# A change to a kernel

A Trainium2 kernel in raw Bass. Each change is traced through the code before it is run; then its result is given, and at the end why.

## The inputs

The reference program's inputs, by name, type and shape:

~~~text
x: float32 [6250, 128]
src: int32 [100000]
dst: int32 [100000]
edge_attr_32: float32 [100000, 32]
L0_gnn_l0_W0: float32 [128, 128]
L0_gnn_l0_b0: float32 [128]
L0_gnn_l0_W1: float32 [128, 128]
L0_gnn_l0_b1: float32 [128]
L0_gnn_l0_mbn_g: float32 [128]
L0_gnn_l0_mbn_b: float32 [128]
L0_gnn_l0_bn_g: float32 [128]
L0_gnn_l0_bn_b: float32 [128]
L0_gnn_l1_W0: float32 [128, 128]
L0_gnn_l1_b0: float32 [128]
L0_gnn_l1_W1: float32 [128, 128]
L0_gnn_l1_b1: float32 [128]
L0_gnn_l1_mbn_g: float32 [128]
L0_gnn_l1_mbn_b: float32 [128]
L0_gnn_l1_bn_g: float32 [128]
L0_gnn_l1_bn_b: float32 [128]
L1_gnn_W_self: float32 [4, 128, 128]
L1_gnn_W_neigh: float32 [4, 128, 128]
L1_gnn_bias: float32 [4, 128]
L2_gnn_W_message: float32 [128, 160]
L2_gnn_W_node: float32 [128, 128]
L2_gnn_W1: float32 [128, 256]
L2_gnn_b1: float32 [128]
L2_gnn_ln1_g: float32 [128]
L2_gnn_ln1_b: float32 [128]
L2_gnn_W2: float32 [128, 128]
L2_gnn_b2: float32 [128]
L2_gnn_ln2_g: float32 [128]
L2_gnn_ln2_b: float32 [128]
L2_gnn_ln_g: float32 [128]
L2_gnn_ln_b: float32 [128]
L3_gnn_W1: float32 [128, 128]
L3_gnn_b1: float32 [128]
L3_gnn_W2: float32 [128, 128]
L3_gnn_b2: float32 [128]
~~~

## The kernel

This version passes the check below. Parts that the changes do not touch are left out, as marked.

~~~python
from contextlib import ExitStack
import concourse.bass as bass
from concourse import mybir
F32 = mybir.dt.float32
F16 = mybir.dt.float16
BF16 = mybir.dt.bfloat16
F8 = mybir.dt.float8e4
I32 = mybir.dt.int32
ALU = mybir.AluOpType
ACT = mybir.ActivationFunctionType
AX = mybir.AxisListType.X
AXY = mybir.AxisListType.XY
P = 128
D = 128
# ... lines 15 to 20 left out
US = 7
NP = NS * SRC_W
STRIP = US * SRC_W
NU = NP // STRIP
# ... lines 25 to 56 left out
GB0 = (NU - 1) * US
# ... lines 58 to 61 left out
NGH = GU * US
# ... lines 63 to 70 left out
    def at(self, value):
        return self.base + value
# ... lines 73 to 76 left out
def chunk_pairs(eng, body):
    with eng.Fori(0, NCH // 2) as q:
        for b in range(2):
            body(q * 2 + b, b)
class Core:
# ... lines 82 to 88 left out
    def sem(self, name, fresh=False):
        if name not in self.sems and self.spare and not fresh:
            self.sems[name] = self.spare.pop()
        elif name not in self.sems:
            self.sems[name] = Sem(self.ctx.enter_context(self.nc.semaphore(name + self.path)))
        return self.sems[name]
# ... lines 95 to 148 left out
def first_stage(k, x, src, dst, small):
    nc = k.nc
    NCHK = NSUP // 2
    with ExitStack() as own:
# ... lines 153 to 174 left out
        rows = sb("rows_w", [P, NROW, COLS], I32)
# ... lines 176 to 193 left out
        turned = [ps(f"turned{i}", [P, 1024], BF16) for i in range(4)]
# ... lines 195 to 214 left out
        def fetch(i):
            return [n for n, (a, b) in enumerate(NFETCH) if a <= i < b][0]
        with nc.Block() as block:
            @block.sync
            def _(sp):
# ... lines 220 to 240 left out
                for i, (a, b) in enumerate(XQ):
# ... lines 242 to 276 left out
            def _(dve):
# ... lines 278 to 354 left out
                for n, (a, b) in enumerate(NFETCH):
# ... lines 356 to 393 left out
            def _(pe):
                T = nc.tensor
                def turn_x(g):
                    if 4 * g in [a for a, b in XQ]:
                        i = [a for a, b in XQ].index(4 * g)
# ... lines 399 to 411 left out
                for g in range(2):
                    for i in range(4):
                        mm = T.transpose(turned[0][:, (4 * g + i) * P:(4 * g + i) * P + NCHK],
                                         cloc[:, g, i, :], k.idb[0:NCHK, 0:NCHK])
                mm.then_inc(loc_T.h, 1)
                for n, (g0, g1) in enumerate(WHALF):
                    for kind in (1, 0):
# ... lines 419 to 422 left out
                        for g in range(g0, g1):
                            mm = T.transpose(turned[(m + 1) % 4][:, (g - g0) * P:(g - g0 + 1) * P],
# ... lines 425 to 430 left out
            def _(act):
                A = nc.scalar
                for i, (a, b) in enumerate(XQ):
# ... lines 434 to 486 left out
                for g in range(2):
                    for i in range(4):
                        ins = A.activation(
                            k.edge_loc[:, g * NCHK:(g + 1) * NCHK, i, :],
                            turned[0][:, (4 * g + i) * P:(4 * g + i) * P + NCHK].unsqueeze(2
                                ).to_broadcast([P, NCHK, 2]), ACT.Copy)
                ins.then_inc(loc_out.h, 1)
                def lists(m):
# ... lines 495 to 497 left out
                    return (to[:, g0 * P:g1 * P, :], turned[(m + 1) % 4][:, 0:(g1 - g0) * P].unsqueeze(2
# ... lines 499 to 512 left out
def build_tables(k):
    nc = k.nc
    with ExitStack() as own:
# ... lines 516 to 528 left out
        excess = sb("excess_g", [P, US], F32)
# ... lines 530 to 534 left out
        stored = [k.sem("stored0"), k.sem("stored1")]
# ... lines 536 to 539 left out
        with nc.Block() as block:
            @block.sync
            def _(sp):
# ... lines 543 to 547 left out
                for s in range(NU):
                    for u0, u1 in ((0, SU),) if s < NU - 1 else ((0, SU // 2), (SU // 2, SU)):
                        sp.wait_ge(moved.h, moved.at((2 * s + (1 if u1 < SU else 2)) * NQUAD))
                        sp.sem_inc(turn_sp.h, 1)
                        sp.dma_start(k.table[:, :, s * SU + u0:s * SU + u1].rearrange("b l u -> l b u"),
                                     units[:, s % 2, :, u0:u1]).then_inc(stored[s % 2].h, 16)
# ... lines 554 to 559 left out
                for b in range(2):
                    sp.wait_ge(stored[b].h, stored[b].at(16 * ((NU + 1 - b) // 2 + 1 - b)))
# ... lines 562 to 567 left out
            def _(dve):
# ... lines 569 to 602 left out
                mine, after = (blocks[:, GB0 % 4 + i:GB0 % 4 + i + US] for i in range(2))
# ... lines 604 to 615 left out
            def _(act):
                A = nc.scalar
                for h in range(NHALF):
                    b = h // 2 % 2
                    if h % 2 == 0 and h >= 4:
                        act.wait_ge(stored[b].h, stored[b].at(h // 4 * 16))
# ... lines 622 to 671 left out
def prepare(k, tbuf):
# ... lines 673 to 679 left out
    jobs = [(k.raw[:, i, :], k.W[name]) for i, name in enumerate(k.turned) if name in k.W]
    jobs.append((k.rows[:, :], k.vectors[:, 0:nv]))
    crossed = [(k.raw[:, k.turned.index("msg"), :], k.W["cross"]), (k.raw_e[:, :], k.W["cross_e"][0:3 * DE])]
# ... lines 683 to 685 left out
    with ExitStack() as own:
# ... lines 687 to 695 left out
        with nc.Block() as block:
# ... lines 697 to 705 left out
            def _(pe):
# ... lines 707 to 709 left out
                for i, (raw, to) in enumerate(jobs):
# ... lines 711 to 715 left out
                for i, (raw, to) in enumerate(crossed):
# ... lines 717 to 726 left out
            def _(act):
                act.dma_start(deg[:, 0, :], k.degrees.rearrange("(p c) -> p c", c=P)).then_inc(deg_in.h, 16)
                for i, (raw, to) in enumerate(jobs):
                    act.wait_ge(w_T.h, w_T.at(i + 1))
                    nc.scalar.activation(to, k.bank[i % 4][:, 0:raw.shape[0]], ACT.Copy).then_inc(w_out.h, 1)
                for i, (raw, to) in enumerate(crossed):
# ... lines 733 to 780 left out
def small_loads(k, w):
    straight = [("a0", w["L0_gnn_l0_W0"]), ("a1", w["L0_gnn_l0_W1"]), ("b0", w["L0_gnn_l1_W0"]),
                ("b1", w["L0_gnn_l1_W1"]), ("g0", w["L3_gnn_W1"]), ("g1", w["L3_gnn_W2"])]
    straight += [(f"self{i}", w["L1_gnn_W_self"][i]) for i in range(4)]
    straight += [(f"neigh{i}", w["L1_gnn_W_neigh"][i]) for i in range(4)]
    turned = [("msg", w["L2_gnn_W_message"][:, 0:D]), ("node", w["L2_gnn_W_node"]),
              ("up_h", w["L2_gnn_W1"][:, 0:D]), ("up_m", w["L2_gnn_W1"][:, D:2 * D]), ("down", w["L2_gnn_W2"])]
    vectors = []
    for i in range(2):
        vectors += [w[f"L0_gnn_l{i}_{n}"] for n in ("b0", "mbn_g", "mbn_b", "b1", "bn_g", "bn_b")]
    vectors += [w["L1_gnn_bias"][i] for i in range(4)]
    vectors += [w[f"L2_gnn_{n}"] for n in ("b1", "ln1_g", "ln1_b", "b2", "ln2_g", "ln2_b", "ln_g", "ln_b")]
    vectors += [w["L3_gnn_b1"], w["L3_gnn_b2"]]
    k.turned = [name for name, _ in turned]
    k.nv = len(vectors)
    k.W = {name: k.weights[:, i, :] for i, (name, _) in enumerate(straight + turned)}
    n = len(straight) + len(turned)
# ... lines 798 to 800 left out
    loads = [(k.raw[:, i, :], a, w_in) for i, (_, a) in enumerate(turned)]
# ... lines 802 to 805 left out
    loads += [(k.rows[i:i + 1, :], a.rearrange("(a f) -> a f", a=1), v_in) for i, a in enumerate(vectors)]
# ... lines 807 to 815 left out
    def at(c):
        return slice(c * CH, (c + 1) * CH)
# ... lines 818 to 930 left out
def product(k, terms, dst, func, bias, stats=False, tbuf=None, group=0, sums=False, lists=False):
    nc = k.nc
    summed, moved = k.sem("summed"), k.sem("moved")
    with nc.Block() as block:
# ... lines 935 to 941 left out
        if lists:
            @block.gpsimd
            def _(pool):
# ... lines 945 to 947 left out
                for n in range(US):
# ... lines 949 to 952 left out
        def _(pe):
            def body(c, b):
                pe.wait_ge(moved.h, moved.at(c + 1))
                for i, (w, v) in enumerate(terms):
# ... lines 957 to 995 left out
        @block.scalar
        def _(act):
            act.wait_ge(stat.h, stat.at(1))
            nc.scalar.activation(mv[:, 2:3], mv[:, 1:2], ACT.Sqrt, bias=k.eps[:, 0:1]).then_inc(bn_root.h, 1)
            with act.Fori(0, NU) as s:
                act.wait_ge(bn_scaled.h, bn_scaled.at(s + 1))
                at = cols(s, STRIP)
                nc.scalar.activation(v[:, at], v[:, at], ACT.Relu, bias=shift)
    k.advance(bn_stat=3, bn_root=1, bn_scaled=NU)
NBUF = 7
RING = 5
PIECES = [(t, lo, hi) for t in (0, 1, 2, 3, NU - 1, 4, 5) for lo, hi in ((0, 4), (4, US))]
NSG = -(-NS // 4)
TILES = [(0, 4), (4, 8), (8, 12), (12, 16), (16, 19), (19, 22), (22, NT)]
NSLOT = 8
TSIZE = NSLOT * TU
def table_buffer(k, over_src=False, groups=2):
    return k.nc.sbuf_tensor(f"tbuf{k.next()}", [P, k.ring * 4 * SU if over_src else groups * 4 * TU], F16)
def load_piece(k, sp, tbuf, s, i, slot=None):
    t, lo, hi = PIECES[i]
    slot = i % NBUF if slot is None else slot
    at = slot * 4 * SU
    sp.dma_start(tbuf[:, at:at + (hi - lo) * SU].rearrange("p (b u) -> p b u", u=SU),
                 k.table[t * US + lo:t * US + hi, :, bass.ds(s * SU, SU)].rearrange("b l u -> l b u")
                 ).then_inc(k.sem(f"table_in{slot}").h, 16)
def width(g):
    return min(4, NS - 4 * g)
def load_turned(k, sp, tbuf, g, h, n=4):
    for b in range(n):
        slot = h * 4 + b
        sp.dma_start_transpose(
            tbuf[:, slot * TU:(slot + 1) * TU].rearrange("p (j l) -> p j l", l=P),
            k.table[bass.ds(g * 4 + b, 1), :, :].rearrange("a l u -> (a l) u")
            ).then_inc(k.sem(f"table_in{slot}").h, 16)
def turned_view(tbuf, h, n):
    return tbuf[:, h * 4 * TU:(h + 1) * 4 * TU].bitcast(F8).rearrange(
        "p (b j l t) -> p b j l t", b=4, l=P, t=2)[:, 0:n]
def turned_done(k, groups=2):
    for h in range(groups):
        for b in range(4):
            k.sem(f"table_in{h * 4 + b}").base += 16 * len([g for g in range(h, NSG, groups) if b < width(g)])
def split_and_pool(k, v, at, dst, factor, weight=None, own=None, load_factor=True, layer=None, keep=False):
    with table_buffer(k, True) as tbuf:
# ... lines 1039 to 1047 stand in the diff
    turned, hi_ok, lo_ok = k.sem("turned"), k.sem("hi_ok"), k.sem("lo_ok")
    scale = k.scales[:, 0, at:at + 1]
    ng = -(-nb // 4)
    def nodes(j):
        return P if over_src or j < XFULL else LASTT
    def nodes_at(j):
        if over_src:
            return slice(j * P, (j + 1) * P)
        return slice(j // 2 * PAIR + j % 2, min(NP, (j // 2 + 1) * PAIR), 2)
    with nc.Block() as block:
        @block.sync
        def _(sp):
            if over_src:
                for i in range(k.ring):
                    load_piece(k, sp, tbuf, 0, i)
            if keep:
                sp.dma_start(k.h_kept, v[:, :]).then_inc(k.sem("v_kept").h, 16)
            for a, b in ROW_STORES if store else ():
                sp.wait_ge(lo_ok.h, lo_ok.at(b))
                store_rows(k, sp, k.hs, 0, 4 * a, min(4 * b, NS))
        @block.vector
        def _(dve):
            V = nc.vector
            if own is not None:
                V.tensor_scalar(k.own_scaled[:, :], own, scale, None, ALU.mult)
            for g in range(ng):
                w, rows = min(4, nb - 4 * g), nodes(4 * g)
                dve.wait_ge(hi_ok.h, hi_ok.at(g + 1))
                V.scalar_tensor_tensor(k.hs[0:rows, 4 * g:4 * g + w, 1, :],
                                       k.bank[g % 4][0:rows, 0:w * P].rearrange("p (a f) -> p a f", f=P), scale[0:rows],
                                       k.hs[0:rows, 4 * g:4 * g + w, 0, :], ALU.mult, ALU.subtract
                                       ).then_inc(lo_ok.h, 1)
        @block.scalar
        def _(act):
            for g in range(ng):
                w, rows = min(4, nb - 4 * g), nodes(4 * g)
                act.wait_ge(turned.h, turned.at(g + 1))
                nc.scalar.activation(k.hs[0:rows, 4 * g:4 * g + w, 0, :],
                                     k.bank[g % 4][0:rows, 0:w * P].rearrange("p (a f) -> p a f", f=P), ACT.Copy,
                                     scale=scale[0:rows]).then_inc(hi_ok.h, 1)
        @block.tensor
        def _(pe):
            for g in range(ng):
# ... lines 1091 to 1100 left out
                mm.then_inc(turned.h, 1)
    k.advance(turned=ng, hi_ok=ng, lo_ok=ng)
def pool_neighbours(k, dst, factor, own, tbuf, load_factor, v, layer, at_scale, keep=False):
    nc = k.nc
    NH = len(PIECES)
    assert NH % NBUF == 0
# ... lines 1107 to 1112 left out
    with nc.Block() as block:
        @block.sync
        def _(sp):
            def piece(s, i):
                sp.wait_ge(used.h, used.at(s * NH + i + 1))
                sp.sem_inc(turn.h, 1)
                load_piece(k, sp, tbuf, s, i)
            for i in range(NBUF, NH):
                piece(0, i)
            with sp.Fori(1, NU) as s:
                for i in range(NH):
                    piece(s, i)
        @block.tensor
        def _(pe):
# ... lines 1127 to 1133 left out
            def strip(s):
                for i, (t, lo, hi) in enumerate(PIECES):
                    b = i % NBUF
                    pe.wait_ge(a_in[b].h, a_in[b].at(s * (16 * NH // NBUF) + 16 * (i // NBUF + 1)))
                    pe.sem_inc(turn_pe.h, 1)
                    counts = tbuf[:, b * 4 * SU:(b + 1) * 4 * SU].bitcast(F8)
                    for h in range(2):
# ... lines 1141 to 1146 left out
                        for r in range(lo, hi):
                            kb = t * US + r
                            for part in range(2):
                                mm = nc.tensor.matmul(
# ... lines 1151 to 1153 left out
                                    stop=(i == NH - 1 and r == hi - 1 and part == 1))
                        if h == 1:
                            mm.then_inc(used.h, 1)
                        elif i == NH - 1:
# ... lines 1158 to 1176 left out
        def _(dve):
# ... lines 1178 to 1186 left out
            with dve.Fori(0, NU) as s:
                for h in range(2):
                    if h == 0:
                        dve.wait_ge(acc_full.h, acc_full.at(s + 1))
                    else:
                        dve.wait_ge(used.h, used.at(s * NH + NH + NBUF))
# ... lines 1193 to 1202 left out
    for b in range(NBUF):
        a_in[b].base += 16 * NU * NH // NBUF
    k.advance(table_used=NU * NH + NBUF, acc_full=NU, acc_read=2 * NU + 2)
# ... lines 1206 to 1313 left out
def pool_with_features(k, dst, tbuf, ea):
    nc = k.nc
    NEA = 3 * DE + 1
    with ExitStack() as own:
# ... lines 1318 to 1341 left out
        with nc.Block() as block:
# ... lines 1343 to 1434 left out
            def _(act):
# ... lines 1436 to 1447 left out
                def piece(n):
# ... lines 1449 to 1468 left out
                for h in range(NHALF):
                    piece(2 * h)
                    if h:
                        read(h - 1, 1 - h % 2)
                    piece(2 * h + 1)
# ... lines 1474 to 1484 left out
def overflow(k, table, gather_at, scatter_at, width, values=None, dst=None, factor=False,
# ... lines 1486 to 1492 left out
    with ExitStack() as ctx:
# ... lines 1494 to 1502 left out
        rows = sb("rows_g", [P, width], F32)
# ... lines 1504 to 1518 left out
        with nc.Block() as block:
            @block.sync
            def _(sp):
# ... lines 1522 to 1540 left out
                for n, (to, at) in enumerate(rebuild or ()):
# ... lines 1542 to 1570 left out
            def _(dve):
# ... lines 1572 to 1606 left out
                for b in range(NS):
# ... lines 1608 to 1615 left out
                    elif own is not None:
# ... lines 1617 to 1675 left out
def elu_stage(k, sums, bias, dst, out=None):
# ... lines 1677 to 1680 left out
    rows = sums[:, :].rearrange("p (b f) -> p b f", f=D)
    def strip(s):
        return slice(s * STRIP, (s + 1) * STRIP)
    def leave(V, dve, s):
        dve.wait_ge(o_T.h, o_T.at(s + 1))
        for i, (b0, b1) in enumerate(((0, 4), (4, US))):
            at = slice((s * US + b0) * P, (s * US + b1) * P)
            V.tensor_tensor(sums[:, at], k.bank[2 * (s % 2) + i][:, 0:(b1 - b0) * P], k.A[:, at], ALU.add
                            ).then_inc(o_copied.h, 1)
    with nc.Block() as block:
# ... lines 1691 to 1714 left out
        if out is not None:
            @block.tensor
            def _(pe):
                for s in range(NU):
# ... lines 1719 to 1721 left out
                    for i in range(US):
                        j = s * US + i
# ... lines 1724 to 1727 left out
            def _(sp):
                for s in range(NU):
                    sp.wait_ge(o_copied.h, o_copied.at(2 * s + 2))
                    b1 = min((s + 1) * US, full)
                    sp.dma_start(out[s * STRIP:b1 * P, :].rearrange("(b p) f -> p b f", p=P), rows[:, s * US:b1, :]
# ... lines 1733 to 1736 left out
HALVES = [(0, 4), (4, US)]
DENSE = NU - 1
LAST_S = NU - 1
CHUNKS = [(0, 0), (0, 1), (1, 0), (1, 1), (2, 0), (2, 1), (LAST_S, 0), (3, 0), (3, 1), (4, 0), (4, 1), (LAST_S, 1),
          (5, 0), (5, 1)]
TURNS = [0, 1, 2, 3, 4, LAST_S, 5]
TURN_AT, TURN_LAST_AT, OWN_AT = 2, 12, 12
GROUPS = [(0, 0), (0, 1), (1, 0), (1, 1), (2, 0), (2, 1), (LAST_S, 0), (3, 0), (3, 1), (LAST_S, 1), (4, 0), (4, 1),
# ... lines 1745 to 1755 left out
    for it in range(slots):
# ... lines 1757 to 1765 left out
def unit_places(first, step):
    places = [first + i * step // 10 for i in range(NGH)]
    return {divmod(p, len(PIECES)): n for n, p in enumerate(places)}
TURNED_UNITS = {at: n for n, at in enumerate(sorted([(s, i) for s in range(1, DENSE) for i in (1, 4, 7, 10)] + [(4, 13)]))}
EARLY_UNITS = unit_places(12, 24)
LATE_UNITS = unit_places(21, 25)
def leaving(places):
    closed = [[s for (s, i), n in places.items() if n == GU * HALVES[q][1] - 1] for q in range(2)]
    return [c for s in range(DENSE) for c in [(LAST_S, q) for q in range(2) if closed[q] == [s]] + [(s, 0), (s, 1)]]
EARLY_CHUNKS = leaving(EARLY_UNITS)
assert leaving(TURNED_UNITS) == CHUNKS and leaving(LATE_UNITS) == CHUNKS
def chunk_of(s, q):
    if s < DENSE:
        return slice(s * STRIP + q * HALF, s * STRIP + (q + 1) * HALF)
    return slice((s * US + HALVES[q][0]) * P, (s * US + HALVES[q][1]) * P)
def chunk_width(s, q):
    return HALF if s < DENSE else (HALVES[q][1] - HALVES[q][0]) * P
def blocks_of(s, q):
    return [s * US + i for i in range(*HALVES[q])]
def group_blocks(g, order=GROUPS):
    b = blocks_of(*order[g])
    return b[0], len(b)
def group_cols(g, order=GROUPS):
    b, n = group_blocks(g, order)
    return slice(b * P, (b + n) * P)
def in_flight(it, lag):
    return ENTERS[it - lag] if 0 <= it - lag < len(ENTERS) else None
def entered(it, lag):
    return len([g for g in ENTERS[:max(0, it - lag + 1)] if g is not None])
def slot_of(g):
    return ENTERS.index(g)
def layer_chain(k, v, dst, layers, scale_at, tbuf, out, w):
    nc = k.nc
    NH = len(PIECES)
    L = len(layers)
    R = k.ring
    kinds = [layer[0] for layer in layers]
    sages, convs = ([l for l in range(L) if kinds[l] == kind] for kind in ("sage", "conv"))
    plain = kinds.index("plain")
    assert plain == NSAGE == len(sages)
    total = L * DENSE * NH
    turning = [l for l in range(L - 1) if kinds[l] == kinds[l + 1]]
    turns = len(turning) * NU
    full = NS - 1
    used, acc_full, acc_read, row_in = k.sem("table_used"), k.sem("acc_full"), k.sem("acc_read"), k.sem("row_in")
    summed, moved = k.sem("layer_summed"), k.sem("layer_moved")
    ready = {"sage": k.sem("layer_ready"), "conv": k.sem("conv_ready")}
    low, exped, top = k.sem("elu_low"), k.sem("elu_exp"), k.sem("elu_top")
    z_full, z_hi, z_lo = k.sem("z_full"), k.sem("z_hi"), k.sem("z_lo")
    o_T, o_copied, o_out = k.sem("o_T"), k.sem("o_copied"), k.sem("o_out")
    hr_out, g_set, g_used, hot_ok, gdl_ok = (k.sem(n) for n in ("hr_out", "g_set", "g_used", "hot_ok", "gdl_ok"))
    g_got = [k.sem(f"g_got{b}", fresh=True) for b in range(2)]
    turned = {(l, s): n * NU + j for n, l in enumerate(turning + [L - 1]) for j, s in enumerate(TURNS)}
    small_in, set_ok, lines_ok = k.sem("u_small"), k.sem("u_set"), k.sem("u_lines")
    pe_U, pe_N1, pe_D, pe_N = k.sem("pe_U"), k.sem("pe_N1"), k.sem("pe_D"), k.sem("pe_N")
    pe_Y, pe_Z, pe_G = k.sem("pe_Y"), k.sem("pe_Z"), k.sem("pe_G")
    act_std, act_U, act_n1, act_N1, act_D = (k.sem(n) for n in ("act_std", "act_U", "act_n1", "act_N1", "act_D"))
    act_n2, act_n3, act_y, act_Y, act_hi = (k.sem(n) for n in ("act_n2", "act_n3", "act_y", "act_Y", "act_hi"))
    dve_r, dve_t, dve_x, dve_lo = (k.sem(n) for n in ("dve_r", "dve_t", "dve_x", "dve_lo"))
# ... lines 1825 to 1831 stand in the diff
    def normed(l):
        return l == plain - 1
    def order(l):
        return EARLY_CHUNKS if kinds[l] == "plain" else CHUNKS
    def count(l, s, q):
        return l * len(CHUNKS) + order(l).index((s, q)) + 1
    def nth(l, s, q):
        return [m for m in range(L) if kinds[m] == kinds[l]].index(l) * len(CHUNKS) + CHUNKS.index((s, q)) + 1
    def before(l, s, q):
        same = [(m, c[0]) for m in sages for c in CHUNKS if c[1] == q]
        i = same.index((l, s))
        return None if i == 0 else nth(*same[i - 1], q)
    def freed(l, s, q):
        same = [(m, c[0]) for m in range(L) for c in order(m) if c[1] == q and (c[0] == LAST_S) == (s == LAST_S)]
        i = same.index((l, s))
        return None if i == 0 else count(*same[i - 1], q)
    def units(l):
        return EARLY_UNITS if normed(l - 1) else LATE_UNITS if renewed(l - 1) else TURNED_UNITS
    def closes(l, s, i):
        h = units(l).get((s, i))
        return [q for q in range(2) if h == GU * HALVES[q][1] - 1]
    def acc(s, q):
        return k.bank[q if s < DENSE else 6 + q][:, 0:chunk_width(s, q)]
    def scale(part, l):
        return k.scales[:, part, scale_at[l]:scale_at[l] + 1]
    def turn_bank(q, n):
        return k.bank[4 + q][:, 0:n * P]
    def event(l, s):
        e = (l, s - 1) if s else (l - 1, DENSE - 1)
        return e if e[0] >= 0 and (e[0] in turning or e[0] == L - 1) else None
    def turns_last(l):
        return l in turning or l == L - 1
    with ExitStack() as own_space:
        def sb(name, shape, dt):
            return own_space.enter_context(nc.sbuf_tensor(f"{name}{k.next()}", shape, dt))
        rows = [k.hs, sb("hs", [P, NS, 2, P], F16)]
        grow = sb("grow", [P, 2, GH, 2 * P], F16)
        hot = k.edge_loc[:, :, :, :].rearrange("p c i t -> p (c i t)")[:, 0:2 * GH * P].bitcast(F16).rearrange(
            "p (b t c) -> p b t c", b=2, c=P)
        out_rows = dst[:, :].rearrange("p (b f) -> p b f", f=D)
        A, C, H, W, vec = k.A, k.C, v, k.W, k.vec
        u1 = k.ln_space[:, 0:1024].rearrange("p (b c) -> p b c", b=2)
        n1f, y = (k.ln_space[:, at:at + 512] for at in (1024, 1536))
        u2 = [k.weights[:, at:at + 4, :].rearrange("p a f -> p (a f)") for at in (0, 6, 10)]
        prow = k.ln_space[:, 2048:2432].rearrange("p (a f) -> p a f", f=D)
        line, mid = (k.ln_space[0:1, at:at + 256].rearrange("p (a f) -> p a f", f=D) for at in (2432, 2688))
        parts = k.ln_space[0:96, 2944:3456].bitcast(BF16).rearrange("p (i a f) -> p i a f", i=2, f=D)
        st = sb("st_u", [P, 16, 6], F32)
        mv = sb("mv_u", [P, 2, 16, 2], F32)
        rs = sb("rs_u", [P, 2, 16], F32)
        sh = sb("sh_u", [P, 2, 16], F32)
        ones = sb("ones_u", [96, P], BF16)
        dinv = sb("dinv_u", [P, NS], F32)
        bankU, bankD, bankN, bankZ = k.bank[2:6]
        free = k.ln_space[:, 3456:3524]
        n_st = free[:, 0:24].rearrange("p (a b) -> p a b", b=6)
        n_mv = free[:, 24:40].rearrange("p (h a b) -> p h a b", h=2, b=2)
        n_rs, n_sh = (free[:, at:at + 8].rearrange("p (h a) -> p h a", h=2) for at in (40, 48))
        with nc.Block() as block:
# ... lines 1891 to 1901 stand in the diff
                    if CHUNKS[g][1]:
                        stores[n] = (plain - 1, g)
                for g in range(NG):
                    l, s, i, h = [at for at, it in ASK.items() if it == slot_of(g) + LAG_Z][0]
                    n = (l * DENSE + s) * NH + i + R + (1 if l > plain else 3)
                    while n in stores:
                        n += 1
                    if GROUPS[g][1] or g >= NG - 2:
                        stores[n] = (plain, g)
                    if GROUPS[g][1]:
                        l, s, i, h = [at for at, it in ASK.items() if it == slot_of(g)][0]
                        factors[(l * DENSE + s) * NH + i + R + 2] = g
                edges = {plain * DENSE * NH + R + 1 + 2 * s: s for s in range(NU)}
                for i, name in enumerate(("L2_gnn_ln2_g", "L2_gnn_ln_g", "L2_gnn_ln_b")):
                    sp.dma_start(prow[:, i, :], w[name].rearrange("(a f) -> a f", a=1).to_broadcast([P, D])
                                 ).then_inc(small_in.h, 16)
                for i, name in enumerate(("L2_gnn_b2", "L2_gnn_ln2_b")):
                    sp.dma_start(line[:, i, :], w[name].rearrange("(a f) -> a f", a=1)).then_inc(small_in.h, 16)
                for n in range(R, total):
                    sp.wait_ge(used.h, used.at(n - R + 1))
                    load_piece(k, sp, tbuf, n // NH % DENSE, n % NH, n % R)
                    if n in edges:
                        s = edges[n]
                        sp.wait_ge(acc_read.h, acc_read.at(plain * len(CHUNKS)))
                        sp.dma_start(k.C[0:3 * DE, s * STRIP:(s + 1) * STRIP],
                                     k.ea_sums[0:3 * DE, ELEFT + s * STRIP:ELEFT + (s + 1) * STRIP]).then_inc(got.h, 16)
                    if n in factors:
                        s = GROUPS[factors[n]][0]
                        sp.wait_ge(pe_U.h, pe_U.at(factors[n] + 1))
                        sp.dma_start(k.C[:, s * STRIP:(s + 1) * STRIP],
                                     k.factors[2:3, s * STRIP:(s + 1) * STRIP].to_broadcast([P, STRIP])
                                     ).then_inc(row_in.h, 16)
                    if n in stores:
                        l, s = stores[n]
                        if normed(l):
# ... lines 1937 to 1950 stand in the diff
                    sp.dma_start(out[s * STRIP:b1 * P, :].rearrange("(b p) f -> p b f", p=P),
                                 out_rows[:, s * US:b1, :]).then_inc(o_out.h, 16)
                    if s == LAST_S:
                        sp.dma_start(out[full * P:N, :], out_rows[0:N - full * P, full, :]).then_inc(o_out.h, 16)
                sp.wait_ge(o_out.h, o_out.at(16 * (NU + 1)))
            @block.gpsimd
            def _(pool):
                g = nc.gpsimd
                bound = pool.to_reg(NP - 1)
                g.memset(grow[:, :, :, :], 0.0).then_inc(g_set.h, 1)
                g.memset(mv[:, :, :, :], 1.0).then_inc(set_ok.h, 1)
                g.memset(parts[:, :, :, :], 0.0).then_inc(set_ok.h, 1)
                g.memset(ones[:, :], 1.0).then_inc(set_ok.h, 1)
                pool.wait_ge(g_set.h, g_set.at(1))
# ... lines 1965 to 1971 stand in the diff
                        g.memset(k.C[3 * DE:3 * DE + 1, :], 1.0).then_inc(c_one.h, 1)
                    pool.wait_ge(hr_out.h, hr_out.at(16 * stored))
                    for i in range(NGH):
                        n = l * NGH + i
                        if n >= 2:
                            pool.wait_ge(g_used.h, g_used.at(n - 1))
                        for t in range(GH):
                            at = 2 * (i % GU * GH + t)
                            g.indirect_dma_start(out=grow[:, n % 2, t, :], out_offset=None, in_=k.hrows[l % 2],
                                                 in_offset=bass.IndirectOffsetOnAxis(k.glist[:, i // GU, at:at + 1], 0),
                                                 bounds_check=bound, oob_is_err=False).then_inc(g_got[n % 2].h, 16)
            @block.tensor
            def _(pe):
                T = nc.tensor
                n_of = {"U": 0, "N1": 0, "D": 0, "Y": 0}
                def itself(l, to, first, n):
                    at = first
                    while at < first + n:
                        b, lane = divmod(at, P)
                        m = min(P - lane, first + n - at)
                        for part in range(2):
                            T.matmul(to[:, at - first:at - first + m], rows[l % 2][:, b, part, :], k.id16[:, lane:lane + m],
                                     start=(part == 0), stop=False, skip_group_check=True)
                        at += m
                def dense_half(l, s, i, h):
                    g, lo, hi = PIECES[i]
                    n = (l * DENSE + s) * NH + i
                    conv = l in convs
                    if h == 0:
                        slot = k.sem(f"table_in{n % R}")
                        pe.wait_ge(slot.h, slot.at(16 * (n // R + 1)))
                    counts = tbuf[:, n % R * 4 * SU:(n % R + 1) * 4 * SU].bitcast(F8)
                    if i == 0:
                        last = freed(l, s, h)
                        if last is not None:
                            pe.wait_ge(acc_read.h, acc_read.at(last))
                        if conv:
                            itself(l, acc(s, h), s * STRIP + h * HALF, HALF)
                    for r in range(lo, hi):
                        for part in range(2):
                            mm = T.matmul(acc(s, h), rows[l % 2][:, g * US + r, part, :],
                                          counts[:, (r - lo) * STRIP + h * HALF:(r - lo) * STRIP + (h + 1) * HALF],
                                          start=(not conv and i == 0 and r == lo and part == 0),
                                          stop=(i == NH - 1 and r == hi - 1 and part == 1), skip_group_check=conv)
                    if h == 1:
                        mm.then_inc(used.h, 1)
                    elif i == NH - 1:
                        mm.then_inc(acc_full.h, 1)
                def gathered(l, i):
# ... lines 2021 to 2023 left out
                    to = acc(LAST_S, q)[:, (b - HALVES[q][0]) * P:(b - HALVES[q][0] + 1) * P]
                    if i % GU == 0:
                        if b == HALVES[q][0]:
                            last = freed(l, LAST_S, q)
# ... lines 2028 to 2047 left out
                def turn(l, s):
                    j = turned[l, s]
                    leaves = l == L - 1
                    pe.wait_ge(ready[kinds[l]].h, ready[kinds[l]].at(nth(l, s, 1)))
                    if j == 0:
                        pe.wait_ge(dinv_ok.h, dinv_ok.at(1))
                    for q in range(2):
                        if leaves and j > turns:
                            pe.wait_ge(o_copied.h, o_copied.at(2 * (j - turns - 1) + q + 1))
                        elif j:
                            pe.wait_ge(z_lo.h, z_lo.at(2 * (j - 1) + q + 1))
                        for i, b in enumerate(blocks_of(s, q)):
# ... lines 2060 to 2066 left out
                def products(bank, g, terms, first, stop_sem):
                    b, n = group_blocks(g)
                    for i in range(n):
                        for m, (side, weights) in enumerate(terms):
# ... lines 2071 to 2084 left out
                def ask(l, it):
# ... lines 2086 to 2106 left out
                    if g is not None:
                        s, q = GROUPS[g]
                        pe.wait_ge(acc_read.h, acc_read.at(count(l, s, q if s == LAST_S else 1)))
                        if g == 0:
                            pe.wait_ge(got.h, got.at(16 * NU))
                            pe.wait_ge(c_one.h, c_one.at(1))
# ... lines 2113 to 2147 left out
                def norm_ask(g):
                    if g < NG:
# ... lines 2150 to 2153 left out
                        else:
                            pe.wait_ge(z_lo.h, z_lo.at(2 * NU * (NSAGE - 1)))
# ... lines 2156 to 2168 left out
                for l in range(L):
                    for s in range(DENSE):
                        for i in range(NH):
                            if l and s == 0 and renewed(l - 1) and i % 2 == 0:
                                src = max(n for n, c in enumerate(GROUPS) if c[0] == PIECES[i][0])
                                pe.wait_ge(dve_lo.h, dve_lo.at(src + 1))
                            elif l and s == 0 and normed(l - 1):
                                if i % 2 == 0:
                                    src = max(n for n, c in enumerate(CHUNKS) if c[0] == PIECES[i][0])
                                    pe.wait_ge(n_lo.h, n_lo.at(src + 1))
                            elif l and s == 0 and l - 1 in turning:
                                if i == 0:
                                    pe.wait_ge(z_lo.h, z_lo.at(2 * (turned[l - 1, DENSE - 1] - 1) + 2))
                                if PIECES[i][0] == DENSE - 1:
                                    pe.wait_ge(z_lo.h, z_lo.at(2 * turned[l - 1, DENSE - 1] + 2))
                            for h in range(2):
                                dense_half(l, s, i, h)
                                if (l, s, i, h) in NORM_ANSWER:
                                    norm_answer(NORM_ANSWER[l, s, i, h] - 1)
                                if (l, s, i, h) in NORM_ASK:
                                    norm_ask(NORM_ASK[l, s, i, h])
                                if (l, s, i, h) in ANSWER:
                                    answer(plain, ANSWER[l, s, i, h])
                                if (l, s, i, h) in ASK:
                                    ask(plain, ASK[l, s, i, h])
                            if i == TURN_AT and event(l, s) is not None:
                                turn(*event(l, s))
                            if i == OWN_AT and l in sages:
                                for q in range(2):
                                    own_term(l, s, q)
                            if i == TURN_LAST_AT and s == DENSE - 1 and turns_last(l):
                                turn(l, LAST_S)
                            if (s, i) in units(l):
                                gathered(l, units(l)[s, i])
                                for q in closes(l, s, i):
                                    if l in sages:
                                        own_term(l, LAST_S, q)
                turn(L - 1, DENSE - 1)
            @block.scalar
            def _(act):
                A_ = nc.scalar
                def high(l, s):
                    if l == L - 1:
                        return
                    for q in range(2):
                        b = blocks_of(s, q)
                        act.wait_ge(z_full.h, z_full.at(2 * turned[l, s] + q + 1))
# ... lines 2216 to 2221 stand in the diff
                        act.wait_ge(moved.h, moved.at(nth(l, s, q)))
                        A_.activation(v[:, at], dst[:, at], layers[l][3], bias=layers[l][4]).then_inc(ready["sage"].h, 1)
                    if l in convs:
                        act.wait_ge(low.h, low.at(nth(l, s, q)))
                        A_.activation(dst[:, at], dst[:, at], ACT.Relu, bias=layers[l][2])
                        A_.activation(v[:, at], v[:, at], ACT.Exp).then_inc(exped.h, 1)
                def normal(it, lag, which, src, to, func, sem):
                    g = in_flight(it, lag)
                    for i in range(group_blocks(g)[1]):
                        n = 4 * which + i
                        ins = A_.activation(to[:, i * P:(i + 1) * P], src[:, i * P:(i + 1) * P], func,
                                            scale=rs[:, it % 2, n:n + 1], bias=sh[:, it % 2, n:n + 1])
                    ins.then_inc(sem.h, 1)
                def renew_step(l, it):
                    if it:
                        act.wait_ge(dve_stats.h, dve_stats.at(it))
                        A_.activation(rs[:, it % 2, :], mv[:, (it - 1) % 2, :, 1], ACT.Sqrt, bias=k.eps[:, 0:1]
                                      ).then_inc(act_std.h, 1)
                    g = in_flight(it, LAG_Z)
                    if g is not None:
                        b, n = group_blocks(g)
                        act.wait_ge(pe_Z.h, pe_Z.at(g + 1))
                        A_.activation(rows[(l + 1) % 2][:, b:b + n, 0, :],
                                      bankZ[:, 0:n * P].rearrange("p (a f) -> p a f", f=P),
                                      ACT.Copy, scale=scale(0, l + 1)).then_inc(act_hi.h, 1)
                    g = in_flight(it, LAG_D)
                    if g is not None:
                        n = group_blocks(g)[1] * P
                        act.wait_ge(pe_D.h, pe_D.at(g + 1))
                        if g >= 3:
                            act.wait_ge(dve_x.h, dve_x.at(g - 2))
                        A_.activation(u2[g % 3][:, 0:n], bankD[:, 0:n], ACT.Relu).then_inc(act_D.h, 1)
                    g = in_flight(it, 0)
                    if g is not None:
                        n = group_blocks(g)[1] * P
                        act.wait_ge(pe_U.h, pe_U.at(g + 1))
                        if g >= 2:
                            act.wait_ge(pe_N1.h, pe_N1.at(g - 1))
                        A_.activation(u1[:, g % 2, 0:n], bankU[:, 0:n], ACT.Relu).then_inc(act_U.h, 1)
                    if it:
                        act.wait_ge(dve_r.h, dve_r.at(it))
                    g = in_flight(it, LAG_N1)
                    if g is not None:
# ... lines 2265 to 2309 left out
                act.wait_ge(used.h, used.at(R))
                act.dma_start(k.C[:, :], k.factors[1:2, :].to_broadcast([P, NP])).then_inc(row_in.h, 16)
                act.wait_ge(set_ok.h, set_ok.at(3))
                for l in range(L):
                    for s in range(DENSE):
                        for i in range(NH):
# ... lines 2316 to 2320 left out
                            if i == TURN_AT and event(l, s) is not None:
                                high(*event(l, s))
                            if (s, i) in units(l):
                                for q in closes(l, s, i):
                                    replace(l, LAST_S, q)
                            if i == TURN_LAST_AT and s == DENSE - 1 and turns_last(l):
                                high(l, LAST_S)
# ... lines 2328 to 2330 left out
            def _(dve):
# ... lines 2332 to 2345 left out
                def turned_in(l, s):
                    j = turned[l, s]
                    for q in range(2):
                        b = blocks_of(s, q)
                        if l < L - 1:
                            dve.wait_ge(z_hi.h, z_hi.at(2 * j + q + 1))
                            to = rows[(l + 1) % 2][:, b[0]:b[-1] + 1, :, :]
                            V.scalar_tensor_tensor(to[:, :, 1, :], turn_bank(q, len(b)).rearrange("p (a f) -> p a f", f=P),
                                                   scale(0, l + 1), to[:, :, 0, :], ALU.mult, ALU.subtract
                                                   ).then_inc(z_lo.h, 1)
# ... lines 2356 to 2359 left out
                def leave_bank(l, s, q):
                    n = count(l, s, q)
                    at = chunk_of(s, q)
                    if s == LAST_S:
                        dve.wait_ge(g_used.h, g_used.at(l * NGH + GU * HALVES[q][1]))
                    elif q == 0:
                        dve.wait_ge(acc_full.h, acc_full.at(l * DENSE + s + 1))
                    else:
                        dve.wait_ge(used.h, used.at((l * DENSE + s + 1) * NH))
# ... lines 2369 to 2415 left out
                def renew_step(l, it):
# ... lines 2417 to 2459 left out
                    elif g0 is None and gD is None:
                        dve.sem_inc(dve_stats.h, 1)
                def norm_step(it):
# ... lines 2463 to 2470 left out
                    if it < NG:
# ... lines 2472 to 2474 left out
                        dve.wait_ge(ready["sage"].h, ready["sage"].at(nth(plain - 1, s, q if s == LAST_S else 1)))
# ... lines 2476 to 2494 left out
                def close(l, s, i):
                    h = units(l)[s, i]
                    hots(l, h + 2)
                    for q in closes(l, s, i):
                        leave_bank(l, LAST_S, q)
                        if l in convs:
                            finish(l, LAST_S, q)
                if k.gdl_missing:
                    lists = k.sem("g_lists")
                    dve.wait_ge(lists.h, lists.at(16 * US))
                    for b in range(US):
# ... lines 2506 to 2513 left out
                V.tensor_copy(dinv[:, :], bankN[:, 0:NS]).then_inc(dinv_ok.h, 1)
# ... lines 2515 to 2517 left out
                for l in range(L):
                    if l and l - 1 not in turning:
                        hots(l, 0)
                        hots(l, 1)
                    for s in range(DENSE):
                        for i in range(NH):
# ... lines 2524 to 2528 left out
                            if i == TURN_AT:
                                if event(l, s) is not None:
                                    turned_in(*event(l, s))
                                if s == 0 and (l == 0 or l - 1 in turning):
                                    hots(l, 0)
                                    hots(l, 1)
                            if (s, i) in units(l) and i < NH - 1:
                                close(l, s, i)
                            if i == TURN_LAST_AT and s == DENSE - 1 and turns_last(l):
                                turned_in(l, LAST_S)
                        if s == 0 and l and renewed(l - 1):
# ... lines 2540 to 2544 left out
                        if (s, NH - 1) in units(l):
                            close(l, s, NH - 1)
                turned_in(L - 1, DENSE - 1)
    k.gdl_missing = False
def update_nodes(k, agg, w, weight, at_scale, tbuf):
# ... lines 2550 to 2553 left out
    with ExitStack() as own:
# ... lines 2555 to 2564 left out
        rows = sb("rows_u", [P, 3, D], F32)
# ... lines 2566 to 2582 left out
        def at(g):
            return slice(g * 512, g * 512 + width(g) * P)
        def block_at(g, i):
            return slice(g * 512 + i * P, g * 512 + (i + 1) * P)
        with nc.Block() as block:
            @block.sync
            def _(sp):
                for i, name in enumerate(("L2_gnn_ln2_g", "L2_gnn_ln_g", "L2_gnn_ln_b")):
                    sp.dma_start(rows[:, i, :], w[name].rearrange("(a f) -> a f", a=1).to_broadcast([P, D])
                                 ).then_inc(small_in.h, 16)
                for i, name in enumerate(("L2_gnn_b2", "L2_gnn_ln2_b")):
# ... lines 2594 to 2604 left out
            def _(pe):
                T = nc.tensor
                def products(bank, g, terms, first, stop_sem):
                    for i in range(width(g)):
                        for n, (v, weights) in enumerate(terms):
# ... lines 2610 to 2612 left out
                def turned(bank, g, v, sem):
# ... lines 2614 to 2624 left out
                def turn_x(g):
                    if g:
                        pe.wait_ge(dve_X.h, dve_X.at(g))
                    turned(XT, g, lambda i: A[:, block_at(g, i)], pe_X)
                update(0)
                turn_x(0)
                for it in range(NIT):
# ... lines 2632 to 2650 left out
                    if live(g):
# ... lines 2652 to 2654 left out
                        turned(N1, g, lambda i: u1[:, g % 2, i * P:(i + 1) * P], pe_N1)
# ... lines 2656 to 2658 left out
                    if live(g):
# ... lines 2660 to 2662 left out
                        turned(TY, g, lambda i: y[:, g % 2, i * P:(i + 1) * P], pe_Y)
# ... lines 2664 to 2733 left out
            def _(dve):
# ... lines 2735 to 2756 left out
                def moments(it, items, last=False):
# ... lines 2758 to 2767 left out
                    elif last:
# ... lines 2769 to 2831 left out
def program(nc, w, out):
    with ExitStack() as ctx:
# ... lines 2834 to 2861 left out
        k.hrows = [nc.dram_tensor(f"hrows{i}", [NP, 2 * P], F16).ap() for i in range(2)]
# ... lines 2863 to 2868 left out
        k.rows = sb("rows", [26, D], F32)
# ... lines 2870 to 2878 left out
        k.gof = sb("gof", [P, US], I32)
# ... lines 2880 to 2897 left out
def network(k, w, out, spilled):
# ... lines 2899 to 2902 left out
    with ExitStack() as ctx:
# ... lines 2904 to 2936 left out
        if not spilled:
            k.glist = ctx.enter_context(nc.sbuf_tensor("glist", [P, US, 2 * GT], I32))
            k.gdl = ctx.enter_context(nc.sbuf_tensor("gdl", [P, US, GT], BF16))
# ... lines 2940 to 2949 left out
        for l, layer in enumerate(layers):
# ... lines 2951 to 2992 left out
~~~

## The check

Each version is built for the chip and then run in the instruction-level simulator with its race detector on. The run must end, and the outputs must be finite and agree with the reference within bounds. A version can fail by a data race, a semaphore race, a deadlock, NaN or inf, wrong values, a read of memory that it has not written, or a refusal by the build. The simulator fills memory that was never written with NaN and refuses most reads of bytes that still belong to an earlier tile.

## Change 1, to the kernel above

~~~diff
--- before.py
+++ after.py
@@ -1039,9 +1039,9 @@
         split_rows(k, v, True, at, weight, own, tbuf, keep)
         pool_neighbours(k, dst, factor, own, tbuf, load_factor, v, layer, at, keep)
 ROW_STORES = [(0, 4), (4, 7), (7, 10), (10, NSG)]
-def store_rows(k, sp, rows, parity, b0, b1):
-    sp.dma_start(k.hrows[parity][b0 * P:b1 * P, :].rearrange("(b p) f -> p b f", p=P),
-                 rows[:, b0:b1, :, :].rearrange("p b a f -> p b (a f)")).then_inc(k.sem("hr_out").h, 16)
+def store_rows(k, eng, rows, parity, b0, b1, stored="hr_out"):
+    eng.dma_start(k.hrows[parity][b0 * P:b1 * P, :].rearrange("(b p) f -> p b f", p=P),
+                 rows[:, b0:b1, :, :].rearrange("p b a f -> p b (a f)")).then_inc(k.sem(stored).h, 16)
 def split_rows(k, v, over_src, at, weight, own, tbuf, keep, store=False):
     nc = k.nc
     nb = NS if over_src else NL
@@ -1825,7 +1825,7 @@
     dve_stats, chain, got = k.sem("dve_stats"), k.sem("u_chain"), k.sem("easum_in")
     n_added, n_turned, n_stats, n_std = k.sem("norm_added"), k.sem("norm_turned"), k.sem("norm_stats"), k.sem("norm_std")
     n_roots, n_y, n_hi, n_back, n_H, n_lo = (k.sem(n) for n in ("norm_roots", "norm_y", "norm_hi", "norm_back", "norm_H", "norm_lo"))
-    c_one, dinv_ok = k.sem("c_one"), k.sem("dinv_ok")
+    c_one, dinv_ok, hr_turned = k.sem("c_one"), k.sem("dinv_ok"), k.sem("hr_turned")
     links = [0]
     def renewed(l):
         return l == plain
@@ -1891,11 +1891,6 @@
             @block.sync
             def _(sp):
                 stores, factors = {}, {}
-                for l in turning:
-                    for j, s in enumerate(TURNS):
-                        piece = (l * DENSE + DENSE - 1) * NH + TURN_LAST_AT if s == LAST_S else (
-                            l * DENSE + s + 1) * NH + TURN_AT
-                        stores[piece + R + 2] = (l, s)
                 for g in range(NG):
                     l, s, i, h = [at for at, it in NORM_ASK.items() if it == g + 1][0]
                     n = (l * DENSE + s) * NH + i + R + (2 if l == plain else 3)
@@ -1937,14 +1932,11 @@
                             b = CHUNKS[s][0] * US
                             sp.wait_ge(n_lo.h, n_lo.at(s + 1))
                             store_rows(k, sp, rows[(l + 1) % 2], (l + 1) % 2, b, b + US)
-                        elif renewed(l):
+                        else:
                             b, m = group_blocks(s)
                             b0 = b if s >= NG - 2 else GROUPS[s][0] * US
                             sp.wait_ge(dve_lo.h, dve_lo.at(s + 1))
                             store_rows(k, sp, rows[(l + 1) % 2], (l + 1) % 2, b0, b + m)
-                        else:
-                            sp.wait_ge(z_lo.h, z_lo.at(2 * turned[l, s] + 2))
-                            store_rows(k, sp, rows[(l + 1) % 2], (l + 1) % 2, s * US, (s + 1) * US)
                 for j, s in enumerate(TURNS):
                     sp.wait_ge(o_copied.h, o_copied.at(2 * j + 2))
                     b1 = min((s + 1) * US, full)
@@ -1965,7 +1957,9 @@
                 pool.wait_ge(gdl_ok.h, gdl_ok.at(1))
                 stored = len(ROW_STORES)
                 for l in range(L):
-                    if l:
+                    if l - 1 in turning:
+                        pool.wait_ge(hr_turned.h, hr_turned.at(16 * NU * (turning.index(l - 1) + 1)))
+                    elif l:
                         stored += NU + 1 if renewed(l - 1) else NU
                     if l == plain:
                         pool.wait_ge(acc_read.h, acc_read.at(plain * len(CHUNKS)))
@@ -2216,6 +2210,8 @@
                         A_.activation(rows[(l + 1) % 2][:, b[0]:b[-1] + 1, 0, :],
                                       turn_bank(q, len(b)).rearrange("p (a f) -> p a f", f=P), ACT.Copy,
                                       scale=scale(0, l + 1)).then_inc(z_hi.h, 1)
+                    act.wait_ge(z_lo.h, z_lo.at(2 * turned[l, s] + 2))
+                    store_rows(k, act, rows[(l + 1) % 2], (l + 1) % 2, s * US, (s + 1) * US, "hr_turned")
                 def replace(l, s, q):
                     at = chunk_of(s, q)
                     if l in sages:
~~~

### Trace

1. The diff, hunk by hunk.
 - `store_rows` takes any engine and a semaphore name, `stored="hr_out"` by default.
 - A new semaphore `hr_turned` is made by `k.sem`.
 - The sync queue's `stores` loses the entries for `turning` layers, 7 per layer.
 - The dispatch in the sync loop drops its third branch, the `z_lo` wait with the `rows` to `hrows` store.
 - The gpsimd loop waits on `hr_turned` after a turning layer, and no longer adds `NU` to `stored` there.
 - `high` on the scalar queue now waits for `z_lo` and issues the store itself, on `hr_turned`.

2. Operands. `act.dma_start` moves `rows[...]` in SBUF to `k.hrows[parity]` in DRAM, F16 to F16, with no cast and no transpose. The Trainium skill's DMA page puts plain copies on SP or ACT, so the queue is legal. The increment is 16. The scalar queue already issues a DMA for `row_in`. No old caller passes a semaphore name, so they stay on `hr_out`.

3. Does the sync dispatch still cover every entry? `stores` now holds only `(plain - 1, g)` and `(plain, g)`. `normed(l)` takes the first kind and `else` the second, which is exactly `renewed`. The bump `while n in stores` can only find fewer collisions, and each remaining store keeps its own `n_lo` or `dve_lo` wait.

4. Counts on `hr_out`. The start is `len(ROW_STORES)` = 4. After the normed layer, 7 chunks with `CHUNKS[g][1]` store, matching `NU`. After the plain layer, groups with second index 1 or `g >= NG - 2` store, matching `NU + 1` as in the passing version. Turning layers add none on either side now. For l = 0, `-1 in turning` is false and `elif l` is false, so `stored` remains 4. The `hr_out` wait that remains at a turned layer asks for an already reached value.

5. Counts on `hr_turned`. `high(l, s)` runs once for each s in `TURNS` for a turning l: s = 0..4 through `event` at (l, s+1, 2), `LAST_S` = 6 at (l, 5, 12), and s = 5 at (l+1, 0, 2). That is 7 stores, 112 increments. The wait for the first turning layer is 112, for the second 224, for the third 336. For l = L - 1, `high` returns before the new lines. The count matches.

6. Can a later layer's store help meet an earlier wait? This is the hazard that the skill describes for several DMAs on one semaphore, where engine completions of a later DMA fill the count. The next layer's first store is (l+1, 0), after `turn(l+1, 0)` on the tensor queue at (s, i) = (1, 2). `TURNED_UNITS` starts at (1, 1), so `gathered(l+1, 0)` comes first on that queue and needs the gather data. Its own wait is among lines left out; the gather itself is issued after `pool.wait_ge(hr_turned.h, ...)`, and `g_got` is what it signals. So the wait of 112 has been met before store 8 exists. For the layer after `plain`, `LATE_UNITS` begins at place 21, (1, 7), later than (1, 2). There, however, the previous `hr_turned` wait belongs to an earlier layer, long passed, and that layer's own gathers use `hr_out`. No store can be counted early.

7. Does the store read finished rows? `high` writes part 0 of the rows and increments `z_hi`; `turned_in` waits `z_hi.at(2 * j + q + 1)`, writes part 1 and increments `z_lo`. The store waits `z_lo.at(2 * turned[l, s] + 2)`, thus both q. The scalar engine's own writes are covered through `z_hi`, so nothing leans on queue order. For j = 0 the values are `z_lo` 2; for `LAST_S` (j = 5) 12; for s = 5 (j = 6) 14. The vector queue runs them in the same order.

8. Is a row buffer overwritten while a store reads it? `rows[(l + 1) % 2]` is next written during layer l + 2 or later. Those writes follow tensor work placed after layer l + 1's gathers, which follow the full `hr_turned` count for l. For the normed and plain layers the same chain holds: their writers depend on tensor work after the gathers of the preceding layer.

9. The DRAM side. A store of layer l goes to `hrows[(l + 1) % 2]`, which the gathers of layer l - 1 read. The tensor queue consumes all of those gathers inside layer l - 1, before `turn(l, 0)`. Two stores to one parity are two layers apart, with the full-count wait of the gpsimd queue between them. Mixed pairs (turned, then normed, on `hr_out`) close by the same chain.

10. Deadlock: the scalar queue now blocks on the vector queue. At (l, s+1, 2) the scalar queue waits for `turned_in(l, s)`, which the vector queue has at the same place. What may stop the vector queue earlier?
 - Among the waits of `leave_bank`, `acc_full`, `used` and `g_used` are tensor increments at or before this place, and the tensor engine is already past `turn`.
 - `finish` in a convolution layer would need `exped` from `replace`. For `LAST_S` both queues put `closes` after the event at the same i, and before the `TURN_LAST_AT` work at 12.
 - `hots` for units up to (s+1, 1) needs tensor work already passed.
 The vector queue therefore reaches `turned_in`, and `z_hi` was incremented before the scalar queue blocked. The short unseen loop parts (2316 to 2320, 2524 to 2528) cannot be checked here.

11. Deadlock through the gpsimd queue. At layer l + 1 its gathers need the s = 5 store, issued at (l+1, 0, 2). Up to that place the tensor queue needs no gather of layer l + 1, since the first unit is at (1, 1). The vector queue calls `hots(l, 0)` only after `turned_in` at i = 2. So the store is issued first and no cycle forms.

12. Renewal and normalisation steps on the scalar queue. Events with a turning layer never fall in the plain layer. In the layer after it, `event(l, 0)` is empty and the first is at s = 1, while the printed renewal tail is for `s == 0`. In the normed layer only (plain - 2, 5) remains, at s = 0, before any chunk of that layer is ready.

13. Removed waits on the sync queue. The `z_lo` wait went together with its store. The table loads use `used`, the `k.C` loads use `acc_read` or `pe_U`, and the output stores use `o_copied`. None rested on `z_lo`.

14. The new semaphore may come from `self.spare`, with `at` adding its base, or be created. The chip has 256 per core; the total in use cannot be formed from the printed lines.

15. Weighing: every printed chain closes. The riskiest new access is the scalar queue's store of `rows` behind a wait on the vector engine. It is closed by `act.wait_ge(z_lo.h, z_lo.at(2 * turned[l, s] + 2))`, and its reuse by the wait on `hr_turned`. The remaining doubt lies in unseen loop lines and the semaphore budget. The forecast is a pass.

Verdict before the run: it passes the check (chance of passing: 86 in 100).

### Result

The version passed the check. It also gave the right result on a Trainium2 chip.

## Why change 1 passed

A near version failed with a semaphore race:

~~~text
SemaphoreRace: Activation (I-26441) increments semaphore 157:hr_out from 640 to 656 and is not ordered after Pool (I-12762)'s wait for it >= 640, which can be met by SP (I-11692) (incremented it to 640) and also by this update: on hardware the wait may pass after either.
~~~

From that version to this one:

~~~diff
--- before.py
+++ after.py
@@ -1040,7 +1040,7 @@
         pool_neighbours(k, dst, factor, own, tbuf, load_factor, v, layer, at, keep)
 ROW_STORES = [(0, 4), (4, 7), (7, 10), (10, NSG)]
-def store_rows(k, sp, rows, parity, b0, b1):
-    sp.dma_start(k.hrows[parity][b0 * P:b1 * P, :].rearrange("(b p) f -> p b f", p=P),
-                 rows[:, b0:b1, :, :].rearrange("p b a f -> p b (a f)")).then_inc(k.sem("hr_out").h, 16)
+def store_rows(k, eng, rows, parity, b0, b1, stored="hr_out"):
+    eng.dma_start(k.hrows[parity][b0 * P:b1 * P, :].rearrange("(b p) f -> p b f", p=P),
+                 rows[:, b0:b1, :, :].rearrange("p b a f -> p b (a f)")).then_inc(k.sem(stored).h, 16)
 def split_rows(k, v, over_src, at, weight, own, tbuf, keep, store=False):
     nc = k.nc
@@ -1826,5 +1826,5 @@
     n_added, n_turned, n_stats, n_std = k.sem("norm_added"), k.sem("norm_turned"), k.sem("norm_stats"), k.sem("norm_std")
     n_roots, n_y, n_hi, n_back, n_H, n_lo = (k.sem(n) for n in ("norm_roots", "norm_y", "norm_hi", "norm_back", "norm_H", "norm_lo"))
-    c_one, dinv_ok = k.sem("c_one"), k.sem("dinv_ok")
+    c_one, dinv_ok, hr_turned = k.sem("c_one"), k.sem("dinv_ok"), k.sem("hr_turned")
     links = [0]
     def renewed(l):
@@ -1958,5 +1958,7 @@
                 stored = len(ROW_STORES)
                 for l in range(L):
-                    if l:
+                    if l - 1 in turning:
+                        pool.wait_ge(hr_turned.h, hr_turned.at(16 * NU * (turning.index(l - 1) + 1)))
+                    elif l:
                         stored += NU + 1 if renewed(l - 1) else NU
                     if l == plain:
@@ -2210,5 +2212,5 @@
                                       scale=scale(0, l + 1)).then_inc(z_hi.h, 1)
                     act.wait_ge(z_lo.h, z_lo.at(2 * turned[l, s] + 2))
-                    store_rows(k, act, rows[(l + 1) % 2], (l + 1) % 2, s * US, (s + 1) * US)
+                    store_rows(k, act, rows[(l + 1) % 2], (l + 1) % 2, s * US, (s + 1) * US, "hr_turned")
                 def replace(l, s, q):
                     at = chunk_of(s, q)
~~~

The fragile place is the layer after `plain`. Gpsimd waits there for the plain layer's stores on `hr_out`, while `high` already issues that layer's own stores. `LATE_UNITS` first gathers at place 21, (1, 7); `high(l, 0)` runs at (1, 2). No gather therefore puts the first scalar store behind the gpsimd wait.

The near version put both kinds of store on `hr_out`. Its total there is 4 + 4·7 + 8 = 40 stores, or 640: exactly the wait in the message. SP raises the count to 640, and the scalar queue's next store raises it to 656 without being ordered after that wait or after the increments that it counts.

This version gives the turned stores `"hr_turned"`, leaves `stored` alone after turning layers, and waits for `16 * NU * (turning.index(l - 1) + 1)`. After `plain`, nothing further increments `hr_out`. After a turning layer, the next `hr_turned` store follows the gather at (1, 1) of `TURNED_UNITS`, hence the wait.

In the kernel before the change, all these `hr_out` stores were on SP. On the Trainium skill's DMA page, completion is not FIFO per issuing engine, and a later DMA's partial increments can fill an earlier count. The deciding rule is this: an increment that can also meet a wait must be ordered after it or after the increments that the wait counts.

The trace in hindsight. The forecast was right. Step 6 decided it: it set `LATE_UNITS` at (1, 7) against the store at (1, 2) and noted that this layer's gathers wait on `hr_out`, apart from `hr_turned`. That is the place where the near version failed. Step 6 also relies on the gather's consumer wait, which is in left-out lines of `gathered`; step 10 names unseen loop parts. The passing build and run settle the deadlock doubts of steps 10 and 11 in the simulator and the semaphore budget of step 14; the chip's right result is a separate observation.

To carry over. When some stores move to another queue but keep a shared DMA semaphore, find for each wait the next increment from the other queue and the line that orders it after the wait or after the increments that the wait counts, especially in a layer whose consumers start later than its first store.
